# A change to a kernel

A Trainium2 kernel in raw Bass. Each change is traced through the code before it is run; then its result is given, and at the end why.

## The inputs

From the reference program:

~~~python
kernel_name = 'mk_sandwich_d1_jaxref_r8_c92947'
_drawn_inputs = setup_inputs
def setup_inputs(seed: int=0):
    np.random.seed(seed)
    _w = jnp.asarray
    def _L0_attn_setup():
        import jax, jax.numpy as jnp
        import numpy as np
        import math
        B, T, D = (4, 512, 256)
        H = 16
        HD = D // H
        L = 64
        K_TOP = 4
        key = jax.random.key(seed)
        ks = jax.random.split(key, 10)
        lim = 1.0 / math.sqrt(D)
        u = lambda k, shape: jax.random.uniform(k, shape, jnp.float32, -lim, lim)
        return {'hidden_states': jax.random.normal(ks[0], (B, T, D), jnp.float32), 'Wq': u(ks[1], (D, D)), 'bq': u(ks[2], (D,)), 'Wk': u(ks[3], (D, D)), 'bk': u(ks[4], (D,)), 'Wv': u(ks[5], (D, D)), 'bv': u(ks[6], (D,)), 'Wo': u(ks[7], (D, D)), 'bo': u(ks[8], (D,)), 'latent_keys': jax.random.normal(ks[9], (L, D), jnp.float32) * 0.1}
    _L0_attn_in = _L0_attn_setup()
    def _L0_ffn_setup():
        import jax, jax.numpy as jnp
        import numpy as np
        HIDDEN = 256
        INTER = 688
        LUT_SIZE = 16
        def _ghost_linear(x, idx, lut):
            w = lut[idx]
            return jnp.einsum('bsh,oh->bso', x, w)
        key = jax.random.key(seed)
        k_x, k_lut, k_g, k_u, k_d = jax.random.split(key, 5)
        x = jax.random.normal(k_x, (2, 512, HIDDEN), dtype=jnp.float32)
        lut = jax.random.normal(k_lut, (LUT_SIZE,), dtype=jnp.float32) * 0.02
        gate_idx = jax.random.randint(k_g, (INTER, HIDDEN), 0, LUT_SIZE, dtype=jnp.int32)
        up_idx = jax.random.randint(k_u, (INTER, HIDDEN), 0, LUT_SIZE, dtype=jnp.int32)
        down_idx = jax.random.randint(k_d, (HIDDEN, INTER), 0, LUT_SIZE, dtype=jnp.int32)
        return {'x': x, 'lut': lut, 'gate_idx': gate_idx, 'up_idx': up_idx, 'down_idx': down_idx}
    _L0_ffn_in = _L0_ffn_setup()
    _d = {'L0_attn_hidden_states': _L0_attn_in['hidden_states'], 'L0_attn_Wq': _L0_attn_in['Wq'], 'L0_attn_bq': _L0_attn_in['bq'], 'L0_attn_Wk': _L0_attn_in['Wk'], 'L0_attn_bk': _L0_attn_in['bk'], 'L0_attn_Wv': _L0_attn_in['Wv'], 'L0_attn_bv': _L0_attn_in['bv'], 'L0_attn_Wo': _L0_attn_in['Wo'], 'L0_attn_bo': _L0_attn_in['bo'], 'L0_attn_latent_keys': _L0_attn_in['latent_keys'], 'L0_ffn_lut': _L0_ffn_in['lut'], 'L0_ffn_gate_idx': _L0_ffn_in['gate_idx'], 'L0_ffn_up_idx': _L0_ffn_in['up_idx'], 'L0_ffn_down_idx': _L0_ffn_in['down_idx']}
    _x0 = _d['L0_attn_hidden_states']
    _d['L0_attn_hidden_states'] = jax.random.normal(jax.random.fold_in(jax.random.key(seed), 1), (1, 2048, 256), dtype=_x0.dtype)
    del _x0
    return _d
def setup_inputs(seed=0):
    import zlib
    import numpy as np
    out = dict(_drawn_inputs(seed))
    spreads = {}
    factors = {'L0_attn_bq': 2.692}
    for name, (base, spread) in spreads.items():
        noise = np.random.default_rng([zlib.crc32(name.encode()), seed]).standard_normal(out[name].shape)
        drawn = base * np.exp(spread * noise) if base else spread * noise
        out[name] = jnp.asarray(drawn.astype(out[name].dtype))
    for name, factor in factors.items():
        out[name] = (out[name] * factor).astype(out[name].dtype)
    return out
~~~

## The kernel

This version passes the check below. Parts that the changes do not touch are left out, as marked.

~~~python
from contextlib import ExitStack
import concourse.bass as bass
from concourse import mybir
F32 = mybir.dt.float32
F32R = mybir.dt.float32r
I32 = mybir.dt.int32
ALU = mybir.AluOpType
ACT = mybir.ActivationFunctionType
AX_X = mybir.AxisListType.X
P = 128
T = 2048
D = 256
H = 16
# ... lines 14 to 17 left out
LUT = 16
EPS = 1e-5
KC = D // P
NT = 2
G = T // (NT * P)
GT = NT * P
HC = H // KC
J = H * L // P
LROW = L + K_TOP
FC = INTER // P
TAIL = INTER - FC * P
TU = 64
NC = FC + 1
GUW = FC * 2 * P + P
WALL = KC * GUW + NC * D
SENTINEL = 3.0e38
MARK = -3.0e38
PIECES = [(i * GUW // 4, GUW // 4) for i in range(4 * KC)] + [(KC * GUW + i * NC * D // 4, NC * D // 4) for i in range(4)]
PW = max(w for _, w in PIECES)
def build(nc, x_d, wq_d, bq_d, wv_d, bv_d, wo_d, bo_d, lat_d, latT_d, lut_d, gi_d, ui_d, di_d, out_d):
    ctx = ExitStack()
    with ctx:
        def sb(name, shape, dt=F32):
            return ctx.enter_context(nc.sbuf_tensor(name, shape, dt))
        def sem(name):
            return ctx.enter_context(nc.semaphore(name))
        x = sb("x", [P, G * NT, D])
        ident = sb("ident", [P, P])
# ... lines 46 to 52 left out
        whi = sb("whi", [P, 3, KC, D], F32R)
        wlo = sb("wlo", [P, 3, KC, D], F32R)
# ... lines 55 to 59 left out
        dn, y = late[:, 0:NT, :], late[:, NT:2 * NT, :]
        lb32 = late[:, :, :].rearrange("p (c t) d -> p c (t d)", c=KC)
        lbhi = sb("lbhi", [P, KC, HC * L], F32R)
        lblo = sb("lblo", [P, KC, HC * L], F32R)
        lw = sb("lw", [P, J, 2 * HD])
        lut = sb("lut", [P, LUT])
        dlut = sb("dlut", [P, LUT // 2])
        idx = sb("idx", [P, WALL], I32)
        bits = sb("bits", [P, 4, PW], I32)
        cand = sb("cand", [P, LUT // 2, PW])
        fhi = sb("fhi", [P, WALL], F32R)
        flo = sb("flo", [P, WALL], F32R)
# ... lines 72 to 78 left out
        xn = sb("xn", [P, NT, D])
        xThi = sb("xThi", [P, KC, GT], F32R)
        xTlo = sb("xTlo", [P, KC, GT], F32R)
        qhi = sb("qhi", [P, KC, GT], F32R)
        qlo = sb("qlo", [P, KC, GT], F32R)
        lg = [sb(f"lg{t}", [P, H, LROW]) for t in range(NT)]
        rep = [sb(f"rep{t}", [P, H, LROW]) for t in range(NT)]
        m8 = [sb(f"m8_{t}", [P, H, 8]) for t in range(NT)]
        e4 = [sb(f"e4_{t}", [P, H, K_TOP]) for t in range(NT)]
        w4 = [sb(f"w4_{t}", [P, H, K_TOP]) for t in range(NT)]
        s4 = [sb(f"s4_{t}", [P, H]) for t in range(NT)]
        r4 = [sb(f"r4_{t}", [P, H]) for t in range(NT)]
        pr = [sb(f"pr{t}", [P, H, L]) for t in range(NT)]
        mk = [sb(f"mk{t}", [P, H, L]) for t in range(NT)]
# ... lines 93 to 99 stand in the diff
        th = sb("th", [P, 2, GT])
        ga = sb("ga", [P, 2, GT])
        h32 = sb("h32", [P, 2, GT])
        hhi = sb("hhi", [P, NC, GT], F32R)
        hlo = sb("hlo", [P, NC, GT], F32R)
        LP = [ctx.enter_context(nc.psum_tensor(f"LP{t}", [P, H * L], F32)) for t in range(NT)]
        GU = [ctx.enter_context(nc.psum_tensor(f"GU{i}", [P, 2, GT], F32)) for i in range(2)]
        X = ctx.enter_context(nc.psum_tensor("X", [P, KC, GT], F32))
        Y = ctx.enter_context(nc.psum_tensor("Y", [P, NT, D], F32))
# ... lines 109 to 112 left out
        s_i = sem("indices_loaded")
# ... lines 114 to 117 left out
        s_dl = sem("lut_steps_made")
        s_bit = sem("index_bits_made")
        s_cand = sem("lut_candidates_made")
        s_sel = sem("lut_selected")
        s_sel_step = sem("lut_level_selected")
        s_fhi = sem("ffn_weights_hi_made")
        s_flo = sem("ffn_weights_lo_made")
# ... lines 125 to 130 left out
        s_xn = sem("xn_made")
        s_xT = sem("xT_in_psum")
        s_xThi = sem("xT_hi")
        s_xTlo = sem("xT_lo")
# ... lines 135 to 142 left out
        s_w4 = sem("top_exps")
        s_s4 = sem("top_sums")
        s_r4 = sem("top_reciprocals")
        s_sh = sem("logits_shifted")
        s_ex = sem("exps")
        s_mk = sem("masks")
        s_pr = sem("probs")
        s_pT = sem("pT_in_psum")
# ... lines 151 to 155 left out
        s_an = sem("attn_out_normed")
        s_x2 = sem("residual_made")
        s_rn = sem("residual_normed")
        s_rT = sem("rT_in_psum")
        s_rThi = sem("rT_hi")
        s_rTlo = sem("rT_lo")
# ... lines 162 to 165 left out
        s_hhi = sem("h_hi")
        s_hlo = sem("h_lo")
        s_dn = sem("down_in_psum")
        s_dnn = sem("down_normed")
        s_y = sem("out_made")
        s_out = sem("out_stored")
        N_LB = HC + 2
# ... lines 173 to 178 stand in the diff
            xg = x_d.rearrange("(g t p) d -> g p t d", p=P, t=NT)
            sp.dma_start(x[:, 0:NT, :], xg[0]).then_inc(s_x0, 16)
            sp.dma_start(w32[:, 0, :, :], wq_d.rearrange("(c p) n -> p c n", p=P)).then_inc(s_w, 16)
# ... lines 182 to 184 left out
            for h in range(HC):
                sp.dma_start(lb32[h * HD:(h + 1) * HD, :, h * L:(h + 1) * L],
                             latT_d.rearrange("(c h d) l -> h d c l", c=KC, h=HC)[h]).then_inc(s_lb, 16)
# ... lines 188 to 193 left out
            for g in range(1, G):
                sp.dma_start(x[:, g * NT:(g + 1) * NT, :], xg[g]).then_inc(s_xr, 16)
            def store(g):
                sp.wait_ge(s_y, g + 1)
                sp.dma_start(out_d[bass.ds(g * GT, GT), :].rearrange("(t p) d -> p t d", p=P), y[:, :, :])\
                  .then_inc(s_out, 16)
            with sp.Fori(0, G) as g:
                store(g)
            sp.wait_ge(s_out, 16 * (G + 1))
        @block.tensor
        def _(pe):
            def split3(out, lhs, rhs, first, last, skip=False):
                (lh, ll), (rh, rl) = lhs, rhs
# ... lines 207 to 218 stand in the diff
                    for c in range(KC):
                        last = split3(GU[0][:, m, :],
# ... lines 221 to 226 stand in the diff
                    for c in range(KC):
                        last = split3(LP[t][:, c * HC * L:(c + 1) * HC * L],
# ... lines 229 to 254 stand in the diff
                    for c in range(KC):
# ... lines 256 to 267 stand in the diff
                for f in range(NC):
                    if f >= 2:
                        pe.wait_ge(s_h, NC * g + f - 1)
                    if f < FC:
                        for u in range(2):
                            for c in range(KC):
                                at = c * GUW + (2 * f + u) * P
                                last = split3(GU[f % 2][:, u, :], [w[:, at:at + P] for w in (fhi, flo)],
                                              [w[:, c, :] for w in (rThi, rTlo)], c == 0, c == KC - 1)
                    else:
                        for c in range(KC):
                            at = c * GUW + 2 * FC * P
# ... lines 280 to 286 stand in the diff
                    pe.wait_ge(s_hlo, NC * g + f + 1)
                    at = KC * GUW + f * D
                    for t in range(NT):
                        last = split3(Y[:, t, :], [w[0:rows, f, t * P:(t + 1) * P] for w in (hhi, hlo)],
# ... lines 291 to 316 stand in the diff
            act.wait_ge(s_pad, 3)
            for c in range(KC):
                at = c * GUW
                pair = idx[:, at:at + 2 * FC * P].rearrange("p (f u n) -> p f u n", u=2, n=P)
                for u, src in ((0, gi_d), (1, ui_d)):
                    rows = src[c * P:(c + 1) * P, :]
                    act.dma_start(pair[:, :, u, :], rows[:, 0:FC * P].rearrange("p (f n) -> p f n", n=P))\
                       .then_inc(s_i, 16)
                    act.dma_start(idx[:, at + 2 * FC * P + u * TU:at + 2 * FC * P + u * TU + TAIL],
                                  rows[:, FC * P:INTER]).then_inc(s_i, 16)
            at = KC * GUW
# ... lines 328 to 346 stand in the diff
                    last = act.activation(qhi[:, m, :], GU[0][:, m, :], ACT.Identity, bias=bqv[:, 0, m:m + 1])
# ... lines 348 to 355 stand in the diff
                act.wait_ge(s_sh, NT * g + t + 1)
                act.activation(pr[t][:, :, :], pr[t][:, :, :], ACT.Exp, scale=HD ** -0.5).then_inc(s_ex, 1)
            def top_exps(g, t):
                act.wait_ge(s_e4, NT * g + t + 1)
                act.activation(w4[t][:, :, :], e4[t][:, :, :], ACT.Exp, scale=HD ** -0.5).then_inc(s_w4, 1)
            def probs_turned(g, t):
                act.wait_ge(s_pT, NT * g + t + 1)
                act.activation(pT[:, :, t * P:(t + 1) * P], LP[t][:, :].rearrange("p (j n) -> p j n", n=P), ACT.Copy)\
                   .then_inc(s_pTs, 1)
            def attn(g):
                act.wait_ge(s_a, g + 1)
                for m in range(KC):
# ... lines 368 to 379 stand in the diff
                act.activation(th[0:rows, f % 2, :], GU[f % 2][0:rows, 0, :], ACT.Tanh, scale=0.5).then_inc(s_th, 1)
            def h_hi(g, f):
                rows = P if f < FC else TAIL
# ... lines 383 to 392 stand in the diff
            for i in range(3):
# ... lines 394 to 454 stand in the diff
                dve.memset(spare[:, :], 0.0)
            def stats(k, src, g):
                for t in range(NT):
                    last = dve.bn_stats(st[k][:, t, :], src(t))
                last.then_inc(s_st[k], 1)
                dve.wait_ge(s_st[k], g + 1)
                held()
                for t in range(NT):
# ... lines 463 to 476 stand in the diff
            def low(dst, src, hi, done):
# ... lines 478 to 484 stand in the diff
                dve.wait_ge(s_qhi, g + 1)
                for m in range(KC):
                    last = biased_low(qlo[:, m, :], GU[0][:, m, :], bqv[:, 0, m:m + 1], qhi[:, m, :])
                last.then_inc(s_qlo, 1)
            def attn(g):
                dve.wait_ge(s_ahi, g + 1)
                for m in range(KC):
                    last = biased_low(alo[:, m, :], X[:, m, :], bqv[:, 1, m:m + 1], ahi[:, m, :])
# ... lines 493 to 503 stand in the diff
                if b == H:
                    last.then_inc(s_top, 1)
            def mark(g, t, a=0, b=H):
                for h in range(a, b):
                    last = dve.match_replace(rep[t][:, h, :], m8[t][:, h, :], lg[t][:, h, :], MARK)
                if b == H:
                    last.then_inc(s_rep, 1)
            def shift_top(g, t):
                dve.wait_ge(s_top, NT * g + t + 1)
                dve.tensor_tensor(e4[t][:, :, :], m8[t][:, :, K_TOP:2 * K_TOP],
                                  m8[t][:, :, K_TOP:K_TOP + 1].broadcast_to([P, H, K_TOP]), ALU.subtract)\
                   .then_inc(s_e4, 1)
            def masks(g, t):
                dve.wait_ge(s_w4, NT * g + t + 1)
                dve.tensor_reduce(s4[t][:, :], w4[t][:, :, :], AX_X, ALU.add).then_inc(s_s4, 1)
                dve.wait_ge(s_s4, NT * g + t + 1)
# ... lines 520 to 526 stand in the diff
            def gate(g, f):
                rows, at, u = (P, 0, 1) if f < FC else (TAIL, TU, 0)
                dve.wait_ge(s_th, NC * g + f + 1)
                dve.scalar_tensor_tensor(ga[0:rows, f % 2, :], th[0:rows, f % 2, :], 1.0, GU[f % 2][0:rows, 0, :],
                                         ALU.add, ALU.mult).then_inc(s_ga, 1)
                dve.wait_ge(s_ga, NC * g + f + 1)
                if f >= 2:
                    dve.wait_ge(s_hhi, NC * g + f - 1)
                    dve.wait_ge(s_hlo, NC * g + f - 1)
                dve.tensor_tensor(h32[0:rows, f % 2, :], ga[0:rows, f % 2, :],
                                  GU[f % 2][at:at + rows, u, :], ALU.mult).then_inc(s_h, 1)
            dve.wait_ge(s_x0, 16)
            stats_x(0)
            dve.wait_ge(s_whi, 1)
            low(lblo[:, :, :], lb32[:, :, :], lbhi[:, :, :], s_wlo)
            for i in range(3):
                dve.wait_ge(s_whi, i + 2)
# ... lines 544 to 630 stand in the diff
            pool.memset(lw[:, :, :], 0.0).then_inc(s_pad, 1)
            for c in range(KC):
                pool.memset(idx[:, c * GUW + 2 * FC * P:(c + 1) * GUW], 0)
            pool.memset(idx[:, KC * GUW + FC * D:WALL], 0).then_inc(s_pad, 2)
# ... lines 635 to 640 left out
            pool.memset(ident[:, :], 0.0).then_inc(s_cst, 1)
            pool.wait_ge(s_cst, 1)
            pool.affine_select(out=ident[:, :], in_=ident[:, :], compare_op=ALU.not_equal, fill=1.0,
                               base=0, pattern=[[-1, P]], channel_multiplier=1).then_inc(s_cst, 1)
            pool.wait_ge(s_cst, 2)
            def rstds(k, g):
                pool.wait_ge(s_mv[k], g + 1)
                pool.tensor_tensor(ve[k][:, :], mv[k][:, :, 1], eps[:, :], ALU.add).then_inc(s_ve[k], 1)
                pool.wait_ge(s_ve[k], g + 1)
                pool.tensor_tensor(rstd[k][:, :], ve[k][:, :], half[:, :], ALU.pow).then_inc(s_rs[k], 1)
                pool.wait_ge(s_rs[k], g + 1)
# ... lines 652 to 664 stand in the diff
            def probs(g, t):
                pool.wait_ge(s_ex, NT * g + t + 1)
                pool.wait_ge(s_mk, NT * g + t + 1)
                pool.tensor_tensor(pr[t][:, :, :], pr[t][:, :, :], mk[t][:, :, :], ALU.mult).then_inc(s_pr, 1)
            def h_lo(g, f):
                rows = P if f < FC else TAIL
                pool.wait_ge(s_hhi, NC * g + f + 1)
                pool.tensor_tensor(hlo[0:rows, f, :], h32[0:rows, f % 2, :], hhi[0:rows, f, :].bitcast(F32),
                                   ALU.subtract).then_inc(s_hlo, 1)
# ... lines 674 to 711 stand in the diff
    from concourse.bass_utils import run_bass_kernel_spmd
    def a(name):
# ... lines 714 to 727 left out
    out = nc.dram_tensor("out", (T, D), F32, kind="ExternalOutput").ap()
    build(nc, *args, out)
    r = run_bass_kernel_spmd(nc, [arrays], core_ids=[0])
    return r.results[0]["out"].reshape(1, T, D)
~~~

## The check

Each version is built for the chip and then run in the instruction-level simulator with its race detector on. The run must end, and the outputs must be finite and agree with the reference within bounds. A version can fail by a data race, a semaphore race, a deadlock, NaN or inf, wrong values, a read of memory that it has not written, or a refusal by the build. The simulator fills memory that was never written with NaN and refuses most reads of bytes that still belong to an earlier tile.

## Change 1, to the kernel above

~~~diff
--- before.py
+++ after.py
@@ -93,7 +93,6 @@
         ahi = sb("ahi", [P, KC, GT], F32R)
         alo = sb("alo", [P, KC, GT], F32R)
         an = sb("an", [P, NT, D])
-        x2 = sb("x2", [P, NT, D])
         rn = sb("rn", [P, NT, D])
         rThi = sb("rThi", [P, KC, GT], F32R)
         rTlo = sb("rTlo", [P, KC, GT], F32R)
@@ -173,6 +172,10 @@
         def after(eng, s, value):
             if not isinstance(value, int) or value > 0:
                 eng.wait_ge(s, value)
+        def tile_of(buffer, g, t):
+            if isinstance(g, int):
+                return buffer[:, NT * g + t, :]
+            return buffer[:, bass.ds(NT * g + t, 1), :].rearrange("p a d -> p (a d)")
         block = ctx.enter_context(nc.Block())
         @block.sync
         def _(sp):
@@ -207,12 +210,18 @@
                 pe.matmul(out, lh, rh, start=first, stop=False, skip_group_check=skip)
                 pe.matmul(out, lh, rl, start=False, stop=False, skip_group_check=skip)
                 return pe.matmul(out, ll, rh, start=False, stop=last, skip_group_check=skip)
-            def front(g):
-                pe.wait_ge(s_xn, g + 1)
+            def turn(src, done):
                 for t in range(NT):
                     for c in range(KC):
-                        last = pe.transpose(X[:, c, t * P:(t + 1) * P], xn[:, t, c * P:(c + 1) * P], ident[:, :])
-                last.then_inc(s_xT, 1)
+                        last = pe.transpose(GU[1][:, c, t * P:(t + 1) * P], src[:, t, c * P:(c + 1) * P], ident[:, :])
+                last.then_inc(done, 1)
+            def turn_x(g):
+                pe.wait_ge(s_xn, g + 1)
+                turn(xn, s_xT)
+            def turn_residual(g):
+                pe.wait_ge(s_rn, g + 1)
+                turn(rn, s_rT)
+            def q(g):
                 pe.wait_ge(s_xThi, g + 1)
                 pe.wait_ge(s_xTlo, g + 1)
                 for m in range(KC):
@@ -221,6 +230,12 @@
                                       [w[:, 0, c, m * P:(m + 1) * P] for w in (whi, wlo)],
                                       [w[:, c, :] for w in (xThi, xTlo)], c == 0, c == KC - 1)
                 last.then_inc(s_q, 1)
+            def v(g):
+                for m in range(KC):
+                    for c in range(KC):
+                        split3(X[:, m, :], [w[:, 1, c, m * P:(m + 1) * P] for w in (whi, wlo)],
+                               [w[:, c, :] for w in (xThi, xTlo)], m == 0 and c == 0, False, skip=True)
+            def logits(g):
                 pe.wait_ge(s_qhi, g + 1)
                 pe.wait_ge(s_qlo, g + 1)
                 for t in range(NT):
@@ -229,26 +244,24 @@
                                       [w[:, c, t * P:(t + 1) * P] for w in (qhi, qlo)],
                                       [w[:, c, :] for w in (lbhi, lblo)], True, True)
                     last.then_inc(s_l, 1)
-            def attend(g):
-                for m in range(KC):
-                    for c in range(KC):
-                        split3(X[:, m, :], [w[:, 1, c, m * P:(m + 1) * P] for w in (whi, wlo)],
-                               [w[:, c, :] for w in (xThi, xTlo)], m == 0 and c == 0, False, skip=True)
+            def turn_probs(g):
                 for t in range(NT):
                     pe.wait_ge(s_pr, NT * g + t + 1)
                     for j in range(J):
                         last = pe.transpose(LP[t][:, j * P:(j + 1) * P],
                                             pr[t][:, 2 * j:2 * j + 2, :].rearrange("p h l -> p (h l)"), ident[:, :])
                     last.then_inc(s_pT, 1)
+            def weigh(g):
                 pe.wait_ge(s_pTs, NT * g + NT)
                 for j in range(J):
                     r, m = 32 * (j % 4), j // 4
                     last = pe.matmul(X[r:r + 2 * HD, m, :], lw[:, j, :], pT[:, j, :], start=False,
                                      stop=True, skip_group_check=True)
                 last.then_inc(s_a, 1)
+            def attn_out(g):
                 pe.wait_ge(s_ahi, g + 1)
                 pe.wait_ge(s_alo, g + 1)
-                after(pe, s_dnn, g)
+                after(pe, s_dnn, g - 1)
                 for t in range(NT):
                     pe.matmul(Y[:, t, :], ones[:, :], bohi[:, :], start=True, stop=False)
                     pe.matmul(Y[:, t, :], ones[:, :], bolo[:, :], start=False, stop=False)
@@ -256,12 +269,6 @@
                         last = split3(Y[:, t, :], [w[:, c, t * P:(t + 1) * P] for w in (ahi, alo)],
                                       [w[:, 2, c, :] for w in (whi, wlo)], False, c == KC - 1)
                 last.then_inc(s_o, 1)
-            def turn_residual(g):
-                pe.wait_ge(s_rn, g + 1)
-                for t in range(NT):
-                    for c in range(KC):
-                        last = pe.transpose(X[:, c, t * P:(t + 1) * P], rn[:, t, c * P:(c + 1) * P], ident[:, :])
-                last.then_inc(s_rT, 1)
             def gate_up(g):
                 pe.wait_ge(s_rThi, g + 1)
                 pe.wait_ge(s_rTlo, g + 1)
@@ -280,7 +287,9 @@
                             last = split3(GU[f % 2][:, 0, :], [w[:, at:at + P] for w in (fhi, flo)],
                                           [w[:, c, :] for w in (rThi, rTlo)], c == 0, c == KC - 1)
                     last.then_inc(s_gu, 1)
-            def down(g):
+            def down(g, after_attn):
+                if after_attn:
+                    pe.wait_ge(s_an, g + 2)
                 for f in range(NC):
                     rows = P if f < FC else TAIL
                     pe.wait_ge(s_hhi, NC * g + f + 1)
@@ -291,26 +300,39 @@
                                       [w[0:rows, at:at + D] for w in (fhi, flo)], f == 0 and t == 0, f == NC - 1,
                                       skip=True)
                 last.then_inc(s_dn, 1)
-            def body(g):
-                front(g + 1)
-                turn_residual(g)
-                gate_up(g)
-                down(g)
-                attend(g + 1)
+            def body(g, ffn=True, attn=True, front=True):
+                if attn:
+                    turn_probs(g + 1)
+                if front:
+                    turn_x(g + 2)
+                if attn:
+                    weigh(g + 1)
+                if front:
+                    q(g + 2)
+                if attn:
+                    attn_out(g + 1)
+                if front:
+                    logits(g + 2)
+                if ffn:
+                    turn_residual(g)
+                if front:
+                    v(g + 2)
+                if ffn:
+                    gate_up(g)
+                    down(g, attn)
             pe.wait_ge(s_cst, 2)
             pe.wait_ge(s_whi, 5)
             pe.wait_ge(s_wlo, 5)
             pe.wait_ge(s_lb, 16 * N_LB)
-            front(0)
-            attend(0)
+            body(-2, ffn=False, attn=False)
+            body(-1, ffn=False)
             pe.wait_ge(s_fhi, len(PIECES))
             pe.wait_ge(s_flo, len(PIECES))
-            with pe.Fori(0, G - 2) as g:
+            body(0)
+            with pe.Fori(1, G - 2) as g:
                 body(g)
-            body(G - 2)
-            turn_residual(G - 1)
-            gate_up(G - 1)
-            down(G - 1)
+            body(G - 2, front=False)
+            body(G - 1, attn=False, front=False)
         @block.scalar
         def _(act):
             act.dma_start(lut[:, :], lut_d.rearrange("(a n) -> a n", a=1).broadcast_to([P, LUT])).then_inc(s_i, 16)
@@ -328,19 +350,17 @@
             act.dma_start(idx[:, at:at + FC * D].rearrange("p (f n) -> p f n", n=D),
                           di_d[0:FC * P, :].rearrange("(f p) n -> p f n", p=P)).then_inc(s_i, 16)
             act.dma_start(idx[0:TAIL, at + FC * D:at + NC * D], di_d[FC * P:INTER, :]).then_inc(s_i, 16)
-            def apply(k, dst, src, g, done, tiles):
+            def apply(k, dst, src, g, done):
                 act.wait_ge(s_nb[k], g + 1)
                 for t in range(NT):
                     last = act.activation(dst[:, t, :], src(t), ACT.Identity, bias=nb[k][:, t:t + 1],
                                           scale=rstd[k][:, t:t + 1])
                 last.then_inc(done, 1)
             def norm_x(g):
-                after(act, s_xT, g)
-                apply("x", xn, lambda t: x[:, NT * g + t, :] if isinstance(g, int)
-                      else x[:, bass.ds(NT * g + t, 1), :].rearrange("p a d -> p (a d)"), g, s_xn, None)
+                apply("x", xn, lambda t: tile_of(x, g, t), g, s_xn)
             def xT(g):
                 act.wait_ge(s_xT, g + 1)
-                act.activation(xThi[:, :, :], X[:, :, :], ACT.Copy).then_inc(s_xThi, 1)
+                act.activation(xThi[:, :, :], GU[1][:, :, :], ACT.Copy).then_inc(s_xThi, 1)
             def q(g):
                 act.wait_ge(s_q, g + 1)
                 for m in range(KC):
@@ -348,8 +368,6 @@
                 last.then_inc(s_qhi, 1)
             def logits(g, t):
                 act.wait_ge(s_l, NT * g + t + 1)
-                after(act, s_mk, NT * (g - 1) + t + 1)
-                after(act, s_sh, NT * (g - 1) + t + 1)
                 act.activation(lg[t][:, :, 0:L], LP[t][:, :].rearrange("p (h l) -> p h l", l=L), ACT.Copy)\
                    .then_inc(s_lg, 1)
             def exps(g, t):
@@ -368,12 +386,12 @@
                     last = act.activation(ahi[:, m, :], X[:, m, :], ACT.Identity, bias=bqv[:, 1, m:m + 1])
                 last.then_inc(s_ahi, 1)
             def norm_attn(g):
-                apply("a", an, lambda t: Y[:, t, :], g, s_an, None)
+                apply("a", an, lambda t: Y[:, t, :], g, s_an)
             def norm_residual(g):
-                apply("r", rn, lambda t: x2[:, t, :], g, s_rn, None)
+                apply("r", rn, lambda t: tile_of(x, g, t), g, s_rn)
             def rT(g):
                 act.wait_ge(s_rT, g + 1)
-                act.activation(rThi[:, :, :], X[:, :, :], ACT.Copy).then_inc(s_rThi, 1)
+                act.activation(rThi[:, :, :], GU[1][:, :, :], ACT.Copy).then_inc(s_rThi, 1)
             def tanh(g, f):
                 rows = P if f < FC else TAIL
                 act.wait_ge(s_gu, NC * g + f + 1)
@@ -383,10 +401,7 @@
                 act.wait_ge(s_h, NC * g + f + 1)
                 act.activation(hhi[0:rows, f, :], h32[0:rows, f % 2, :], ACT.Copy).then_inc(s_hhi, 1)
             def norm_down(g):
-                apply("d", dn, lambda t: Y[:, t, :], g, s_dnn, None)
-            def front_part(g):
-                xT(g)
-                q(g)
+                apply("d", dn, lambda t: Y[:, t, :], g, s_dnn)
             act.wait_ge(s_w, 16 * 6)
             act.wait_ge(s_lb, 16 * N_LB)
             act.activation(lbhi[:, :, :], lb32[:, :, :], ACT.Copy).then_inc(s_whi, 1)
@@ -394,61 +409,71 @@
                 act.activation(whi[:, i, :, :], w32[:, i, :, :], ACT.Copy).then_inc(s_whi, 1)
             act.activation(bohi[:, :], bo32[:, :], ACT.Copy).then_inc(s_whi, 1)
             norm_x(0)
-            xT(0)
-            q(0)
-            logits(0, 0)
-            logits(0, 1)
-            exps(0, 0)
-            top_exps(0, 0)
-            exps(0, 1)
-            top_exps(0, 1)
-            norm_x(1)
-            probs_turned(0, 0)
-            probs_turned(0, 1)
-            attn(0)
-            for i, (a, w) in enumerate(PIECES):
-                act.wait_ge(s_bit, i + 1)
-                for j in range(LUT // 2):
-                    last = act.activation(cand[:, j, 0:w], bits[:, 0, 0:w], ACT.Identity,
-                                          bias=lut[:, 2 * j:2 * j + 1], scale=dlut[:, j:j + 1])
-                last.then_inc(s_cand, 1)
-                act.wait_ge(s_sel, i + 1)
-                act.activation(fhi[:, a:a + w], cand[:, 0, 0:w], ACT.Copy, scale=1.0 if a < KC * GUW else 0.5)\
-                   .then_inc(s_fhi, 1)
-            def body(g, front=True, ahead=True):
-                if front:
-                    xT(g + 1)
-                norm_attn(g)
-                if front:
-                    q(g + 1)
-                    logits(g + 1, 0)
-                norm_residual(g)
-                if front:
-                    logits(g + 1, 1)
-                rT(g)
-                if front:
-                    top_exps(g + 1, 0)
-                    exps(g + 1, 0)
-                tanh(g, 0)
-                for f in range(1, NC):
-                    tanh(g, f)
-                    h_hi(g, f - 1)
-                    if front and f == 3:
-                        top_exps(g + 1, 1)
-                        exps(g + 1, 1)
-                h_hi(g, NC - 1)
-                if ahead:
-                    norm_x(g + 2)
-                if front:
+            def ffn_weights(pieces):
+                for i in pieces:
+                    a, w = PIECES[i]
+                    act.wait_ge(s_bit, i + 1)
+                    for j in range(LUT // 2):
+                        last = act.activation(cand[:, j, 0:w], bits[:, 0, 0:w], ACT.Identity,
+                                              bias=lut[:, 2 * j:2 * j + 1], scale=dlut[:, j:j + 1])
+                    last.then_inc(s_cand, 1)
+                    act.wait_ge(s_sel, i + 1)
+                    act.activation(fhi[:, a:a + w], cand[:, 0, 0:w], ACT.Copy, scale=1.0 if a < KC * GUW else 0.5)\
+                       .then_inc(s_fhi, 1)
+            def body(g, ffn=True, attn_=True, front=True, ahead=True):
+                if attn_:
                     probs_turned(g + 1, 0)
                     probs_turned(g + 1, 1)
-                norm_down(g)
-                if front:
+                if front:
+                    xT(g + 2)
+                if attn_:
                     attn(g + 1)
-            with act.Fori(0, G - 2) as g:
+                if front:
+                    q(g + 2)
+                if ffn and not front:
+                    rT(g)
+                if attn_:
+                    norm_attn(g + 1)
+                if front:
+                    logits(g + 2, 0)
+                    logits(g + 2, 1)
+                if ffn and front:
+                    rT(g)
+                if front and not ffn:
+                    top_exps(g + 2, 0)
+                    exps(g + 2, 0)
+                    top_exps(g + 2, 1)
+                    exps(g + 2, 1)
+                if ffn:
+                    tanh(g, 0)
+                    for f in range(1, NC):
+                        tanh(g, f)
+                        h_hi(g, f - 1)
+                        if front and f == 1:
+                            top_exps(g + 2, 0)
+                            exps(g + 2, 0)
+                        if attn_ and f == 2:
+                            norm_residual(g + 1)
+                        if front and f == 3:
+                            top_exps(g + 2, 1)
+                            exps(g + 2, 1)
+                    h_hi(g, NC - 1)
+                elif attn_:
+                    norm_residual(g + 1)
+                if ahead:
+                    norm_x(g + 3)
+                if ffn:
+                    norm_down(g)
+            body(-2, ffn=False, attn_=False)
+            ffn_weights(range(0, len(PIECES) // 2))
+            body(-1, ffn=False)
+            ffn_weights(range(len(PIECES) // 2, len(PIECES)))
+            body(0)
+            with act.Fori(1, G - 3) as g:
                 body(g)
-            body(G - 2, ahead=False)
-            body(G - 1, front=False, ahead=False)
+            body(G - 3, ahead=False)
+            body(G - 2, front=False, ahead=False)
+            body(G - 1, attn_=False, front=False, ahead=False)
         @block.vector
         def _(dve):
             def held():
@@ -463,14 +488,13 @@
                     last = dve.bn_aggr(mv[k][:, t, :], st[k][:, t, :])
                 last.then_inc(s_mv[k], 1)
             def stats_x(g):
-                stats("x", lambda t: x[:, NT * g + t, :] if isinstance(g, int)
-                      else x[:, bass.ds(NT * g + t, 1), :].rearrange("p a d -> p (a d)"), g)
+                stats("x", lambda t: tile_of(x, g, t), g)
             def stats_attn(g):
                 dve.wait_ge(s_o, g + 1)
                 stats("a", lambda t: Y[:, t, :], g)
             def stats_residual(g):
                 dve.wait_ge(s_x2, g + 1)
-                stats("r", lambda t: x2[:, t, :], g)
+                stats("r", lambda t: tile_of(x, g, t), g)
             def stats_down(g):
                 dve.wait_ge(s_dn, g + 1)
                 stats("d", lambda t: Y[:, t, :], g)
@@ -478,7 +502,7 @@
                 return dve.tensor_tensor(dst, src, hi.bitcast(F32), ALU.subtract).then_inc(done, 1)
             def xT(g):
                 dve.wait_ge(s_xThi, g + 1)
-                low(xTlo[:, :, :], X[:, :, :], xThi[:, :, :], s_xTlo)
+                low(xTlo[:, :, :], GU[1][:, :, :], xThi[:, :, :], s_xTlo)
             def biased_low(dst, src, bias, hi):
                 return dve.scalar_tensor_tensor(dst, src, bias, hi.bitcast(F32), ALU.add, ALU.subtract)
             def q(g):
@@ -493,11 +517,10 @@
                 last.then_inc(s_alo, 1)
             def rT(g):
                 dve.wait_ge(s_rThi, g + 1)
-                low(rTlo[:, :, :], X[:, :, :], rThi[:, :, :], s_rTlo)
+                low(rTlo[:, :, :], GU[1][:, :, :], rThi[:, :, :], s_rTlo)
             def top(g, t, a=0, b=H):
                 if a == 0:
                     dve.wait_ge(s_lg, NT * g + t + 1)
-                    after(dve, s_sh, NT * (g - 1) + t + 1)
                     held()
                 for h in range(a, b):
                     last = dve.max(m8[t][:, h, :], lg[t][:, h, :])
@@ -520,7 +543,6 @@
                 dve.reciprocal(r4[t][:, :], s4[t][:, :]).then_inc(s_r4, 1)
                 dve.wait_ge(s_r4, NT * g + t + 1)
                 dve.wait_ge(s_rep, NT * g + t + 1)
-                after(dve, s_pr, NT * (g - 1) + t + 1)
                 dve.scalar_tensor_tensor(mk[t][:, :, :], rep[t][:, :, 0:L], MARK,
                                          r4[t][:, :].rearrange("p (h a) -> p h a", a=1).broadcast_to([P, H, L]),
                                          ALU.is_equal, ALU.mult).then_inc(s_mk, 1)
@@ -544,87 +566,96 @@
                 low(wlo[:, i, :, :], w32[:, i, :, :], whi[:, i, :, :], s_wlo)
             dve.wait_ge(s_whi, 5)
             low(bolo[:, :], bo32[:, :], bohi[:, :], s_wlo)
-            xT(0)
-            q(0)
-            top(0, 0)
-            shift_top(0, 0)
-            mark(0, 0)
-            masks(0, 0)
-            top(0, 1)
-            shift_top(0, 1)
-            mark(0, 1)
-            masks(0, 1)
+            pairs = lut[:, :].rearrange("p (j e) -> p j e", e=2)
+            def ffn_weights(pieces):
+                if pieces[0] == 0:
+                    dve.wait_ge(s_i, 16 * (3 + 4 * KC))
+                    dve.tensor_tensor(dlut[:, :], pairs[:, :, 1], pairs[:, :, 0], ALU.subtract).then_inc(s_dl, 1)
+                    dve.wait_ge(s_dl, 1)
+                for i in pieces:
+                    a, w = PIECES[i]
+                    if i:
+                        dve.wait_ge(s_fhi, i)
+                    for b in range(4):
+                        last = dve.tensor_scalar(bits[:, b, 0:w], idx[:, a:a + w], 1 << b, None, ALU.bitwise_and)
+                    last.then_inc(s_bit, 1)
+                    dve.wait_ge(s_bit, i + 1)
+                    dve.wait_ge(s_cand, i + 1)
+                    for b in range(1, 4):
+                        step = 1 << (b - 1)
+                        for j in range(0, LUT // 2, 2 * step):
+                            last = dve.copy_predicated(cand[:, j, 0:w], bits[:, b, 0:w], cand[:, j + step, 0:w])
+                        if b < 3:
+                            last.then_inc(s_sel_step, 1)
+                            dve.wait_ge(s_sel_step, 2 * i + b)
+                    last.then_inc(s_sel, 1)
+                    dve.wait_ge(s_sel, i + 1)
+                    dve.wait_ge(s_fhi, i + 1)
+                    dve.scalar_tensor_tensor(flo[:, a:a + w], cand[:, 0, 0:w], 1.0 if a < KC * GUW else 0.5,
+                                             fhi[:, a:a + w].bitcast(F32), ALU.mult, ALU.subtract).then_inc(s_flo, 1)
+                    dve.wait_ge(s_flo, i + 1)
+            def body(g, ffn=True, attn_=True, front=True, ahead=True):
+                if front:
+                    xT(g + 2)
+                if attn_:
+                    attn(g + 1)
+                if front:
+                    q(g + 2)
+                if ffn and not front:
+                    rT(g)
+                if attn_:
+                    stats_attn(g + 1)
+                if front:
+                    top(g + 2, 0)
+                    shift_top(g + 2, 0)
+                if ffn and front:
+                    rT(g)
+                if front:
+                    mark(g + 2, 0)
+                if attn_ and front:
+                    stats_residual(g + 1)
+                if front:
+                    masks(g + 2, 0)
+                if ffn:
+                    gate(g, 0)
+                if front:
+                    top(g + 2, 1, 0, HC)
+                if ffn:
+                    gate(g, 1)
+                if attn_ and not front:
+                    stats_residual(g + 1)
+                if front:
+                    top(g + 2, 1, HC, H)
+                    shift_top(g + 2, 1)
+                if ffn:
+                    gate(g, 2)
+                if front:
+                    mark(g + 2, 1, 0, HC)
+                if ffn:
+                    gate(g, 3)
+                if front:
+                    mark(g + 2, 1, HC, H)
+                if ffn:
+                    gate(g, 4)
+                if front:
+                    masks(g + 2, 1)
+                if ffn:
+                    gate(g, 5)
+                if ahead:
+                    stats_x(g + 3)
+                if ffn:
+                    stats_down(g)
             dve.wait_ge(s_xr, 16 * (G - 1))
-            stats_x(1)
-            attn(0)
-            dve.wait_ge(s_i, 16 * (3 + 4 * KC))
-            pairs = lut[:, :].rearrange("p (j e) -> p j e", e=2)
-            dve.tensor_tensor(dlut[:, :], pairs[:, :, 1], pairs[:, :, 0], ALU.subtract).then_inc(s_dl, 1)
-            n_sel = 0
-            for i, (a, w) in enumerate(PIECES):
-                if i:
-                    dve.wait_ge(s_fhi, i)
-                dve.wait_ge(s_sel, i) if i else None
-                for b in range(4):
-                    last = dve.tensor_scalar(bits[:, b, 0:w], idx[:, a:a + w], 1 << b, None, ALU.bitwise_and)
-                if i == 0:
-                    dve.wait_ge(s_dl, 1)
-                last.then_inc(s_bit, 1)
-                dve.wait_ge(s_bit, i + 1)
-                dve.wait_ge(s_cand, i + 1)
-                for b in range(1, 4):
-                    step = 1 << (b - 1)
-                    for j in range(0, LUT // 2, 2 * step):
-                        last = dve.copy_predicated(cand[:, j, 0:w], bits[:, b, 0:w], cand[:, j + step, 0:w])
-                        n_sel += 1
-                    if b < 3:
-                        last.then_inc(s_sel_step, 1)
-                        dve.wait_ge(s_sel_step, 2 * i + b)
-                last.then_inc(s_sel, 1)
-                dve.wait_ge(s_sel, i + 1)
-                dve.wait_ge(s_fhi, i + 1)
-                dve.scalar_tensor_tensor(flo[:, a:a + w], cand[:, 0, 0:w], 1.0 if a < KC * GUW else 0.5,
-                                         fhi[:, a:a + w].bitcast(F32), ALU.mult, ALU.subtract).then_inc(s_flo, 1)
-                dve.wait_ge(s_flo, i + 1)
-            def body(g, front=True, ahead=True):
-                if front:
-                    xT(g + 1)
-                stats_attn(g)
-                if front:
-                    q(g + 1)
-                    top(g + 1, 0)
-                    shift_top(g + 1, 0)
-                stats_residual(g)
-                if front:
-                    mark(g + 1, 0)
-                rT(g)
-                if front:
-                    masks(g + 1, 0)
-                    top(g + 1, 1, 0, HC)
-                gate(g, 0)
-                if front:
-                    top(g + 1, 1, HC, H)
-                    shift_top(g + 1, 1)
-                gate(g, 1)
-                if front:
-                    mark(g + 1, 1, 0, HC)
-                gate(g, 2)
-                if front:
-                    mark(g + 1, 1, HC, H)
-                gate(g, 3)
-                if front:
-                    masks(g + 1, 1)
-                gate(g, 4)
-                gate(g, 5)
-                if ahead:
-                    stats_x(g + 2)
-                stats_down(g)
-                if front:
-                    attn(g + 1)
-            with dve.Fori(0, G - 2) as g:
+            body(-2, ffn=False, attn_=False)
+            ffn_weights(range(0, len(PIECES) // 2))
+            body(-1, ffn=False)
+            ffn_weights(range(len(PIECES) // 2, len(PIECES)))
+            body(0)
+            with dve.Fori(1, G - 3) as g:
                 body(g)
-            body(G - 2, ahead=False)
-            body(G - 1, front=False, ahead=False)
+            body(G - 3, ahead=False)
+            body(G - 2, front=False, ahead=False)
+            body(G - 1, attn_=False, front=False, ahead=False)
         @block.gpsimd
         def _(pool):
             pool.memset(lb32[:, :, :], 0.0)
@@ -652,13 +683,13 @@
                 pool.tensor_tensor(mr[k][:, :], mv[k][:, :, 0], rstd[k][:, :], ALU.mult).then_inc(s_mr[k], 1)
                 pool.wait_ge(s_mr[k], g + 1)
                 pool.tensor_tensor(nb[k][:, :], mr[k][:, :], minus[:, :], ALU.mult).then_inc(s_nb[k], 1)
+            def rows_of(g):
+                return x[:, NT * g:NT * g + NT, :] if isinstance(g, int) else x[:, bass.ds(NT * g, NT), :]
             def residual(g):
                 pool.wait_ge(s_an, g + 1)
-                src = x[:, NT * g:NT * g + NT, :] if isinstance(g, int) else x[:, bass.ds(NT * g, NT), :]
-                pool.tensor_tensor(x2[:, :, :], an[:, :, :], src, ALU.add).then_inc(s_x2, 1)
+                pool.tensor_tensor(rows_of(g), an[:, :, :], rows_of(g), ALU.add).then_inc(s_x2, 1)
             def shift(g, t):
                 pool.wait_ge(s_top, NT * g + t + 1)
-                after(pool, s_pT, NT * (g - 1) + t + 1)
                 pool.tensor_tensor(pr[t][:, :, :], lg[t][:, :, 0:L],
                                    m8[t][:, :, K_TOP:K_TOP + 1].broadcast_to([P, H, L]), ALU.subtract)\
                     .then_inc(s_sh, 1)
@@ -674,38 +705,41 @@
             def output(g):
                 pool.wait_ge(s_dnn, g + 1)
                 pool.wait_ge(s_out, 16 * (g + 1))
-                pool.tensor_tensor(y[:, :, :], dn[:, :, :], x2[:, :, :], ALU.add).then_inc(s_y, 1)
+                pool.tensor_tensor(y[:, :, :], dn[:, :, :], rows_of(g), ALU.add).then_inc(s_y, 1)
+            def body(g, ffn=True, attn=True, front=True, ahead=True):
+                if attn:
+                    rstds("a", g + 1)
+                    residual(g + 1)
+                if front:
+                    shift(g + 2, 0)
+                if attn:
+                    rstds("r", g + 1)
+                if front:
+                    probs(g + 2, 0)
+                if ffn:
+                    h_lo(g, 0)
+                    h_lo(g, 1)
+                if front:
+                    shift(g + 2, 1)
+                if ffn:
+                    for f in range(2, NC):
+                        h_lo(g, f)
+                if front:
+                    probs(g + 2, 1)
+                if ahead:
+                    rstds("x", g + 3)
+                if ffn:
+                    rstds("d", g)
+                    output(g)
             rstds("x", 0)
-            shift(0, 0)
-            probs(0, 0)
-            shift(0, 1)
-            probs(0, 1)
-            rstds("x", 1)
-            def body(g, front=True, ahead=True):
-                rstds("a", g)
-                residual(g)
-                rstds("r", g)
-                if front:
-                    shift(g + 1, 0)
-                    probs(g + 1, 0)
-                h_lo(g, 0)
-                h_lo(g, 1)
-                if front:
-                    shift(g + 1, 1)
-                h_lo(g, 2)
-                h_lo(g, 3)
-                if front:
-                    probs(g + 1, 1)
-                h_lo(g, 4)
-                h_lo(g, 5)
-                if ahead:
-                    rstds("x", g + 2)
-                rstds("d", g)
-                output(g)
-            with pool.Fori(0, G - 2) as g:
+            body(-2, ffn=False, attn=False)
+            body(-1, ffn=False)
+            body(0)
+            with pool.Fori(1, G - 3) as g:
                 body(g)
-            body(G - 2, ahead=False)
-            body(G - 1, front=False, ahead=False)
+            body(G - 3, ahead=False)
+            body(G - 2, front=False, ahead=False)
+            body(G - 1, attn=False, front=False, ahead=False)
 def kernel(**inputs):
     import numpy as np
     import concourse.bacc as bacc
~~~

### Trace

1. Hunks in order.
- Buffers: `x2` is dropped.
- Helper: `tile_of` is added for `x`.
- PE: `turn` writes both transposes to `GU[1]`, which were in `X`. `front` and `attend` split into `turn_x`, `q`, `v`, `logits`, `turn_probs`, `weigh` and `attn_out`. `attn_out` waits `s_dnn` at `g - 1`, and `down` may wait `s_an`.
- PE body: three stages, ffn(g), attn(g+1), front(g+2).
- ACT: `apply` loses an argument, and the waits in `norm_x` and `logits` go. `xT` and `rT` read `GU[1]`. Weight building is split in halves, and the body is reordered.
- DVE: `after` waits are removed from `top` and `masks`, the body is reordered, and `ffn_weights` is halved.
- Pool: the residual is written in place into `x`, the wait in `shift` goes, and the body is reordered.

2. Constants. G = 2048/256 = 8, NT = 2, KC = 2. FC = 5 (688 // 128), TAIL = 48, NC = 6. PIECES has 12 entries, so halves of 6. PSUM: LP 2 × 2 banks, GU 2 × 1, X 1, Y 1, which is 8 in all and unchanged.

3. Do the trip counts agree? On PE, front covers 0 and 1 before `body(0)`, 2 in it, 3..7 in `Fori(1, G - 2)`, and none in `body(6)` and `body(7)`. On ACT, DVE and Pool, `Fori(1, 5)` runs g = 1..4, then 5, 6 and 7 follow singly. `norm_x(g + 3)` yields 1..7 after `norm_x(0)`. The counts match.

4. `GU[1]`: can `turn_x(g+2)` overwrite what `gate(g-1, 5)` still reads? PE's `down(g-1)` waits `s_hhi` for f = 5. `h_hi` waits `s_h`, and `s_h` comes from the gate that reads `GU[1]`. That orders it, and it also covers `turn_residual(6)` with front off. Between `turn_x(g+2)` and `turn_residual(g)`, PE's `q` waits `s_xThi` and `s_xTlo`. Before f = 1 of `gate_up`, `s_rThi` and `s_rTlo` are waited for.

5. `X`: `v(g+2)` starts after `attn_out(g+1)` has waited `s_ahi` and `s_alo`. Nothing else now writes `X` before `weigh(g+2)` adds with `start=False`. The one start clears the written bits of the whole bank, and the m = 1 columns then overwrite, as the Trainium skill's PSUM page describes.

6. `Y`: `attn_out(g+1)` waits `s_dnn` ≥ g, that is, `norm_down(g-1)`. `down(g, True)` waits `s_an` ≥ g + 2. In `body(7)`, `down(7)` has no such wait. It waits `s_hhi` ≥ 43, from an ACT instruction after `norm_down(6)` on ACT's FIFO queue, so `Y` is free.

7. Removed waits. `lg[t]` of group g+2 is written after `s_l`. PE reaches `logits(g+2)` only after `turn_probs(g+1)` waited `s_pr`, which implies `s_mk`, `s_rep`, `s_ex` and `s_sh` of g+1. The same chain continues through `s_lg` and `s_top` and covers `m8`, `mk` and `pr`. For `xn`, `xT(g+2)` waits `s_xT` before `norm_x(g+3)`. These waits were redundant in the new order.

8. In-place `x`: `residual(g+1)` waits `s_an`, which follows all reads of those rows by `stats_x` and `norm_x`. `stats_residual` waits `s_x2`, and `norm_residual` waits `s_nb["r"]`. `output(g)` reads the rows later on the same Pool queue, after `s_dnn`. The operand and output patterns are the same rows.

9. Liveness of the opening trips. `body(-2)`: DVE does `top(0,0)`, `shift_top(0,0)`, `mark`, `masks(0,0)`. With `front and not ffn`, ACT does `top_exps(0,0)` right after `logits`, waiting only `s_e4`. `masks(0,0)` waits `s_w4` ≥ 1 and is met. t = 1 follows alike. In `ffn_weights`, DVE's `s_i` wait is 16 × 11 = 176, which matches 1 + 8 + 2 transfers. In `body(-1)`, `norm_attn(0)` gets `s_nb["a"]` from Pool, and `residual(0)` then feeds DVE's `stats_residual(0)` before `masks(1,0)`. ACT issues `top_exps(1,0)` directly. `s_w4` ends at 4.

10. Liveness of `body(0)`, the first with ffn. ACT: `probs_turned(1,·)`, `xT(2)`, `attn(1)`, `q(2)`, `norm_attn(1)`, `logits(2,0)`, `logits(2,1)`, `rT(0)`, `tanh(0,0)`. Then comes the loop at f = 1: `tanh(0,1)`, `h_hi(0,0)`, and only after that "if front and f == 1: top_exps(g + 2, 0)".
DVE: `xT(2)`, `attn(1)`, `q(2)`, `stats_attn(1)`, `top(2,0)`, `shift_top(2,0)`, `rT(0)`, `mark(2,0)`, `stats_residual(1)`, `masks(2,0)`, and only then `gate(0,0)`.
Does something meet the wait in `masks(2,0)`? It is `dve.wait_ge(s_w4, NT * g + t + 1)` with g = 2, t = 0, so 5. `s_w4` stands at 4. Its only increment is in `top_exps`, and the fifth is `top_exps(2,0)`.

11. Can ACT get to `top_exps(2,0)`? Before it stands `h_hi(0,0)`: `act.wait_ge(s_h, NC * g + f + 1)` = 1. `s_h` is incremented only by `gate`, in "ALU.mult).then_inc(s_h, 1)". The first is `gate(0,0)`, which DVE has queued behind `masks(2,0)`. So ACT waits for DVE's `gate(0,0)`, and DVE waits for ACT's `top_exps(2,0)`.
Could another engine break the cycle? PE does not increment `s_h` or `s_w4`, and neither does Pool. Both queues are in program order, with the wait blocking what follows. In the old order `top_exps(g + 1, 0)` stood before `tanh(g, 0)`, so `masks` was satisfied first; the new order moved it past `h_hi(g, 0)`.

12. Does anything stop the run earlier? PE in `body(0)` reaches `gate_up(0)`, fills f = 0 and 1, and stops at f = 2 on `s_h` ≥ 1. Pool does `shift(2,0)` and `rstds("r",1)`, then stops in `probs(2,0)` at `s_ex`, since `exps(2,0)` also sits behind `h_hi(0,0)`. All engines stall in the same place.

13. t = 1 for comparison: `top_exps(2,1)` is at f = 3, after `h_hi(0,2)`, which needs `gate(0,2)`. DVE has `gate(0,2)` before `masks(2,1)`, so that pairing would be live. Only t = 0 closes a cycle.

14. Weighing. The bank moves, removed waits and in-place residual are ordered by the lines quoted. The cycle between `masks(2,0)` and `h_hi(0,0)` is met on every schedule in `body(0)`, before any output is stored. No race or bad value was found ahead of it. The forecast is a deadlock.

Verdict before the run: it deadlocks (chance of passing: 3 in 100).

### Result

The version deadlocked.

~~~text
DeadlockException: Deadlock detected!
simulate(): machine quiescent with 54 timeline(s) still parked — deadlock:
  core 0 I-1236: parked on SemWait { wait: SyncWait { sync_type: semaphore, id: 174, ant_name: Some("h_made"), wait_mode: sem_ge_imm, wait_value: Some(1), wait_reg: None }, receive_overhead_ns: 8 }
  core 0 I-2067: parked on SemWait { wait: SyncWait { sync_type: semaphore, id: 152, ant_name: Some("top_exps"), wait_mode: sem_ge_imm, wait_value: Some(5), wait_reg: None }, receive_overhead_ns: 7 }
[cut]
~~~

## Trying a fix

Step 11 found it: `h_made` waiting for 1 is ACT's `h_hi(0, 0)`, and `top_exps` waiting for 5 is DVE's `masks(2, 0)`; the rest of the message is cut. `top_exps(g + 2, 0)` must precede `h_hi(g, 0)`; moving it within f = 1 keeps the stages and DVE's order.

~~~diff
--- before.py
+++ after.py
@@ -449,8 +449,8 @@
                     for f in range(1, NC):
                         tanh(g, f)
-                        h_hi(g, f - 1)
                         if front and f == 1:
                             top_exps(g + 2, 0)
                             exps(g + 2, 0)
+                        h_hi(g, f - 1)
                         if attn_ and f == 2:
                             norm_residual(g + 1)
~~~

`tanh(g, 0)` and `tanh(g, 1)` need only PE's first two gate fills, `top_exps(g + 2, 0)` needs `shift_top`, and `exps(g + 2, 0)` needs Pool's `shift`; none waits for a gate. `masks(g + 2, 0)` then releases `gate(g, 0)`. No count or buffer changes. The remaining risk is a race or a second cycle that the stall hid; the later pairings, the in-place residual and the drained trips trace clean. Chance of passing: 87 in 100.

The patched version passed the check.

The run confirms that this order ends and passes; the patched version was not run on a chip. The patch cures the fault. It gives up having `h_hi(g, 0)` ahead of `top_exps(g + 2, 0)` and `exps(g + 2, 0)` on ACT. The try ties `h_made` at 1 to ACT alone, but PE's "pe.wait_ge(s_h, NC * g + f - 1)" also gives 1 at f = 2. The declaration that gives `s_h` the name `h_made` is left out, so the name is matched by the wait's value and by the cycle of step 11. No other place needs mending.

## Why change 1 failed

The deciding rule is that an engine's queue stops at an unmet wait; in the code, the increment that each engine awaited lay behind the other engine's unmet wait. The Trainium skill's hang page gives unsatisfiable semaphore waits as a cause of hangs, so a chip would hang too (not run). Before the change, ACT issued `top_exps(g + 1, 0)` before the first `tanh`, free of any gate.

The trace in hindsight. The forecast of a deadlock was right. Steps 10 and 11 decided it, and step 12's PE wait fits as well.

Step 13 correctly limited the fault to t = 0: the patched version keeps `top_exps(g + 2, 1)` at f = 3 after `h_hi(g, 2)`. Its pass supports the closures on the bank moves, dropped waits and in-place residual in the simulator. Step 2's bank count leans on L = 64, whose definition in the kernel is left out.

To carry over. When a change reorders the stages of a software pipeline on several engines, pair each wait with its increment in the first iteration that runs all stages, and in the opening and drained iterations too. Check that no increment is queued behind a wait that, directly or through other engines, can be met only after that increment.
